# A change to a kernel

A Trainium2 kernel in raw Bass. Each change is traced through the code before it is run; then its result is given, and at the end why.

## The inputs

The reference program's inputs, by name, type and shape:

~~~text
x: float32 [100000, 128]
src: int32 [25000]
dst: int32 [25000]
edge_attr_4: float32 [25000, 4]
edge_attr_8: float32 [25000, 8]
edge_type_8: int32 [25000]
edge_weight: float32 [25000]
node_vec1: float32 [100000, 1]
node_vec1_n2: float32 [100000, 1]
L0_gnn_weight: float32 [128, 128]
L0_gnn_bias: float32 [128]
L1_gnn_W1: float32 [128, 128]
L1_gnn_b1: float32 [128]
L1_gnn_Wg: float32 [128, 128]
L1_gnn_att_src: float32 [1, 4, 32]
L1_gnn_att_dst: float32 [1, 4, 32]
L1_gnn_bias_g: float32 [128]
L1_gnn_W2: float32 [128, 128]
L1_gnn_b2: float32 [128]
L2_gnn_hyperedge_weight: float32 [20000]
L2_gnn_W: float32 [128, 128]
L2_gnn_b: float32 [128]
L3_gnn_w1_s: float32 [32, 32]
L3_gnn_w1_v: float32 [32, 32]
L3_gnn_Wfc1: float32 [8, 64]
L3_gnn_Wfc2: float32 [64, 128]
L3_gnn_w2_s: float32 [2, 32, 32]
L3_gnn_w2_v: float32 [2, 32, 32]
~~~

## The kernel

This version passes the check below. Parts that the changes do not touch are left out, as marked.

~~~python
import math
from contextlib import ExitStack
import concourse.bass as bass
from concourse import mybir
N, E, D = 100000, 25000, 128
M = 20000
H, C = 4, 32
MUL, NSC, HID = 32, 8, 64
P = 128
TILES = math.ceil(E / P)
EP = TILES * P
F = 256
LANES = EP // F
GROUP = 4
NG = TILES // GROUP
GE = GROUP * P
UNROLL = 4
ROW = 132
COL_A, COL_B, COL_HW, COL_DV = 128, 129, 130, 131
SPARE = UNROLL * GROUP * P
TABLE = N + 1 + SPARE
REC = 16
# ... lines 23 to 28 stand in the diff
PER_LANE = N // P
CHUNK = 11
NCHUNK = PER_LANE // CHUNK
LEFT = N - PER_LANE * P
DBUF = 3
SIGN = -2147483648
fp32 = mybir.dt.float32
i32 = mybir.dt.int32
class Group:
    def __init__(self, step, place):
        self.step, self.place = step, place
        self.g = step * UNROLL + place
        self.slot = place % 2
    def use(self, slots=2):
        return self.step * (UNROLL // slots) + self.place // slots
    def before(self, n=1):
# ... lines 45 to 78 left out
    def link(self, ins):
        self.need(self.done(ins))
# ... lines 81 to 98 left out
def build_gnn(nc, x, src, dst, edge_attr_4, edge_attr_8, edge_weight, node_vec1, node_vec1_n2,
# ... lines 100 to 103 left out
    AX = mybir.AxisListType
    rec_raw = nc.dram_tensor("rec_raw", (EP, REC), fp32).ap()
    rec_d = nc.dram_tensor("rec_d", (EP, REC), fp32).ap()
    keys_dram = {k: nc.dram_tensor(f"keys_{k}", (EP + 2,), fp32).ap() for k in ("dst", "clip", "src")}
    he_dram = nc.dram_tensor("he", (EP, D), fp32).ap()
    w_dram = nc.dram_tensor("edge_w", (P, TILES * 2 * D), fp32).ap()
    ctx = ExitStack()
    with ctx:
# ... lines 112 to 115 left out
        bank = [ctx.enter_context(nc.psum_tensor(f"bank{k}", [P, 512], fp32)) for k in range(8)]
        big = sb("big", [P, TILES * ROW])
        work = sb("work", [P, 14000])
        rec = sb("rec", [P, TILES * REC])
        rec_s = sb("rec_s", [P, TILES * 4])
        sc_s = sb("sc_s", [P, TILES * 4])
        sc_d = sb("sc_d", [P, TILES * 4])
        al = sb("al", [P, TILES * H])
        key_col = {k: sb(f"key_{k}", [P, TILES]) for k in ("dst", "clip", "src")}
        cnt_col = sb("cnt_col", [P, TILES])
        steps_down = sb("steps_down", [1, 1], i32)
        wt_col = sb("wt_col", [P, TILES])
        hsc_col = sb("hsc_col", [P, TILES])
        dvis_s = sb("dvis_s", [P, TILES])
        idx = {k: sb(f"idx_{k}", [P, TILES], i32)
               for k in ("e_d", "e_s", "src_d", "dst_d", "add_d", "dst_s", "last_s", "add_s")}
        ident = sb("ident", [P, P])
        pos = sb("pos", [P, F], i32)
# ... lines 134 to 152 left out
        rec_st = big[:, 0:4096]
        src_i, dst_i = big[:, 4096:4352].bitcast(i32), big[:, 4352:4608].bitcast(i32)
        wt_in, at4_in, at8_in = big[:, 4608:4864], big[:, 4864:5888], big[:, 5888:7936]
# ... lines 156 to 158 left out
        key_f, tmp_f = lane_bufs[6], lane_bufs[7]
        tmp_g = big[:, 10240:10496]
        next_i = tmp_g.bitcast(i32)
# ... lines 162 to 168 left out
        zeros = big[:, LB + ROW:LB + ROW + SPARE // P * ROW]
        assert LB + (SPARE // P + 1) * ROW <= TILES * ROW
        hw_last = wv_st[:, 95:96]
        worst = wv_st[:, 94:95]
        SC = 2400
        wk = [work[0:LANES, SC + k * F:SC + (k + 1) * F] for k in range(15)]
        keyl, prevl, nextl, sprev, snext, eqp, eqn, isl = wk[0:8]
        fa, fb, posf, trash = wk[8:12]
        clipl, clprev, clnext = wk[12:15]
        SC += 15 * F
        ends, endz, carry = (work[0:LANES, SC + 4 * k:SC + 4 * k + 4] for k in range(3))
        rows, run = work[0:4, SC + 16:SC + 272], work[0:4, SC + 272:SC + 372]
        SC += 384
        alb, fw, bw, tt4 = (work[0:LANES, SC + k * H * F:SC + (k + 1) * H * F] for k in range(4))
# ... lines 183 to 185 left out
        asked, answered = sem("pe_asked"), sem("pe_answered")
        pads_ready, raw_in, rec_ready, raw_stored = sem("pads_ready"), sem("raw_in"), sem("rec_ready"), sem("raw_stored")
# ... lines 188 to 192 left out
        keys_ready, keys_stored, keys_in = sem("keys_ready"), sem("keys_stored"), sem("keys_in")
        e_ready = sem("sorted_edges_ready")
        recs_ready, recs_stored = sem("recs_ready"), sem("recs_stored")
        exp_asked, exp_done = sem("exp_asked"), sem("exp_done")
        stage = sem("stage_done")
        flag_ready = sem("flag_ready")
# ... lines 199 to 204 left out
        def load_unsorted(eng):
            eng.wait_ge(flag_ready, 1)
# ... lines 207 to 295 left out
        def _(sp):
# ... lines 297 to 321 left out
            sp.dma_start(hw_last, hw[M - 1:M].partition_broadcast(P)).then_inc(dvec_in, 16)
# ... lines 323 to 325 left out
            sp.dma_start(nvh[full:full + 1, 0:rest], hw[full * PER_LANE:M].unsqueeze(0)).then_inc(dvec_in, 16)
# ... lines 327 to 337 left out
            sp.dma_start(left_rows[:, 0:D], x[P * PER_LANE:N, :]).then_inc(left_in, 16)
            sp.dma_start(left_rows[:, COL_A:COL_A + 1], node_vec1[P * PER_LANE:N, :]).then_inc(left_in, 16)
            sp.dma_start(left_rows[:, COL_B:COL_B + 1], node_vec1_n2[P * PER_LANE:N, :]).then_inc(left_in, 16)
            sp.wait_ge(left_sum, 1)
            sp.dma_start(table[P * PER_LANE:N, :], left_rows).then_inc(left_out, 16)
            sp.dma_start(table[N:N + 1, :], zeros[0:1, 0:ROW]).then_inc(left_out, 16)
            sp.dma_start(table[N + 1:TABLE, :].rearrange("(p r) c -> p (r c)", p=P), zeros[:, 0:SPARE // P * ROW]
# ... lines 345 to 374 left out
            def body(G):
                load_keys(sp, G, "clip", S2, "S2")
# ... lines 377 to 398 left out
        def _(pool):
# ... lines 400 to 404 left out
            g_.memset(ident[:, :], 0.0).then_inc(consts_ready, 1)
            g_.iota(pos[:, :], pattern=[[1, F]], base=0, channel_multiplier=F)
# ... lines 407 to 411 left out
            g_.affine_select(out=ident[:, :], in_=ident[:, :], compare_op=ALU.not_equal, fill=1.0, base=0,
                             pattern=[[-1, P]], channel_multiplier=1).then_inc(consts_ready, 1)
            taken = {"gather": 0, "add": 0}
# ... lines 415 to 445 left out
            def adds(name, of, ready=None, ring_=dl4_r):
                def move(G):
# ... lines 448 to 452 left out
                    for k in range(GROUP):
                        g_.indirect_dma_start(table[:, :], bass.IndirectOffsetOnAxis(ap=idxa_r[G.place][:, k:k + 1], axis=0),
                                              ring_[G.place][:, k * ROW:(k + 1) * ROW], None, compute_op=ALU.add
                                              ).then_inc(added.of(G), 16)
                return with_indices("add", of, name, move)
            pool.wait_ge(raw_stored, 16)
            unsorted = load_unsorted(pool)
            with pool.If(unsorted > 0):
                pool.wait_ge(e_ready, 1)
                for_groups(pool, gathers("P1", rec_raw, [idx["e_d"]], R["taken"], REC))
            with pool.If(unsorted < 1):
# ... lines 464 to 466 left out
            for_groups(pool, gathers("P2", rec_d, [idx["e_s"]], R["taken"], REC, done_before=NG))
            stage_end(pool, 1)
            for_groups(pool, gathers("S0", table, [idx["dst_s"]]))
            rows_in.wait_all(pool, "S0")
            for_groups(pool, adds("S0", [idx["add_s"]], ring_=rows_r))
            added.wait_all(pool, "S0")
            stage_end(pool, 2)
            for_groups(pool, gathers("S1", table, [idx["src_d"], idx["dst_d"]], S1["taken"], ring_=rows8_r))
            stage_end(pool, 3)
            stage_end(pool, 4)
            for_groups(pool, adds("S1b", [idx["add_d"]], S1b["kept"]))
            added.wait_all(pool, "S1b")
            stage_end(pool, 5)
            for_groups(pool, gathers("S2", table, [idx["src_d"]], S2["taken"]))
            stage_end(pool, 6)
            take = gathers("S3", he_dram, [idx["last_s"]], S3["sums"], D)
            add = adds("S3", [idx["add_s"]], S3["kept"], dl4h_r)
            def body(G):
                take(G)
                if G.from_(3):
                    add(G.before(3))
            for_groups(pool, body)
            for g in (NG - 3, NG - 2, NG - 1):
                add(group(g))
            added.wait_all(pool, "S3")
            stage_end(pool, 7)
            for_groups(pool, gathers("S4", table, [idx["src_d"]]))
            rows_in.wait_all(pool, "S4")
            for_groups(pool, adds("S4", [idx["add_d"]], ring_=rows_r))
# ... lines 496 to 498 left out
        def _(pe):
            T = nc.tensor
            count = [0]
            def asked_next():
                count[0] += 1
                pe.wait_ge(asked, count[0])
            def flip_blocks(of, cols_of, n_in, width):
                for b in range(2):
                    last = T.transpose(bank[0][0:width, b * n_in:(b + 1) * n_in], cols_of(of, b), ident[0:n_in, 0:n_in])
                last.then_inc(answered, 1)
            lane_blocks = lambda ap, b: ap[:, b * P:(b + 1) * P]
            col_blocks = lambda ap, b: ap[:, b::2]
            def carries(n, row):
                asked_next()
                T.transpose(bank[1][0:n, 0:LANES], ends[:, 0:n], ident[0:LANES, 0:LANES])
                T.transpose(bank[1][0:n, LANES:2 * LANES], endz[:, 0:n], ident[0:LANES, 0:LANES]).then_inc(answered, 1)
                asked_next()
# ... lines 516 to 521 stand in the diff
                T.transpose(bank[0][:, k * P:(k + 1) * P], wts[w][:, :], ident[:, :])
# ... lines 523 to 534 stand in the diff
                asked_next()
# ... lines 536 to 562 stand in the diff
            def sum_tiles(G, S, rhs, lhs, out, ready):
                pe.wait_ge(S["sel"], G.g + 1)
                if ready:
                    pe.wait_ge(S[ready], G.g + 1)
                if G.from_(2):
                    pe.wait_ge(S["chained"], G.g - 1)
                for t in range(GROUP):
                    last = T.matmul(out[:, t * P:(t + 1) * P], lhs[:, t * P:(t + 1) * P], rhs[:, t * P:(t + 1) * P],
                                    start=True, stop=True)
                return last
            def sums(G):
                pe.wait_ge(S0["selw"], G.g + 1)
                sum_tiles(G, S0, selw_r[G.slot], h_r[G.slot], bank[G.slot], "h")
                for t in range(GROUP):
                    last = T.matmul(bank[2 + G.slot][0:1, t * P:(t + 1) * P], small[G.slot][:, 64 + t:65 + t],
                                    sel_r[G.slot][:, t * P:(t + 1) * P], start=True, stop=True)
                last.then_inc(S0["sums"], 1)
            def delta(G):
# ... lines 581 to 583 left out
                for t in range(GROUP):
                    T.matmul(bank[4 + G.slot][:, t * P:(t + 1) * P], uT_r[G.slot][:, t * P:(t + 1) * P],
                             wts["W0"][:, :], start=True, stop=True)
                for t in range(GROUP):
                    last = T.matmul(bank[6 + G.slot][:, t:t + 1], row_r[G.slot][0:1, t * P:(t + 1) * P], one[0:1, 0:1],
# ... lines 589 to 597 left out
            def turn(G):
# ... lines 599 to 601 left out
                for t in range(W8):
                    last = T.transpose(bank[t // 4][:, t % 4 * P:(t % 4 + 1) * P], h8[G.slot][:, t * P:(t + 1) * P], ident[:, :])
                last.then_inc(S1["hT"], 1)
            def first(G):
# ... lines 606 to 608 left out
                for k in range(2):
                    last = T.matmul(bank[2 + k][:, :], wts["W1T"][:, :], hT8[:, k * 512:(k + 1) * 512], start=True, stop=True)
                last.then_inc(S1["xx"], 1)
            def second(G):
# ... lines 613 to 616 left out
                for t in range(GROUP):
                    T.matmul(bank[4][:, t * P:(t + 1) * P], xxT8[:, t * P:(t + 1) * P], wts["WgT"][:, :], start=True, stop=True)
                for t in range(GROUP):
                    o = bank[5][:, t * H:(t + 1) * H]
                    T.matmul(o, xxT8[:, t * P:(t + 1) * P], attw[:, 0:4], start=True, stop=False)
                    last = T.matmul(o, xxT8[:, 512 + t * P:512 + (t + 1) * P], attw[:, 4:8], start=False, stop=True)
# ... lines 623 to 631 left out
            asked_next()
            alc = al[:, :].rearrange("p (t h) -> p t h", h=H)
            for h in range(H):
                for b in range(2):
                    c0 = (h % 2) * F + b * P
                    last = T.transpose(bank[2 + h // 2][0:LANES, c0:c0 + P], alc[:, b::2, h], ident[:, :])
            last.then_inc(answered, 1)
            carries(H, fwd_row)
            carries(H, bwd_row)
            carries(H, fwd_row)
            carries(H, bwd_row)
            asked_next()
            for h in range(H):
                for b in range(2):
                    c0 = (h % 2) * TILES + b * LANES
                    last = T.transpose(bank[2 + h // 2][:, c0:c0 + LANES], tt4[:, h * F + b * P:h * F + (b + 1) * P],
                                       ident[0:LANES, 0:LANES])
            last.then_inc(answered, 1)
# ... lines 650 to 652 left out
            def delta(G):
# ... lines 654 to 656 left out
                for t in range(GROUP):
                    o = bank[4 + G.slot][:, t * P:(t + 1) * P]
                    T.matmul(o, one[0:1, :], negc1[0:1, :], start=True, stop=False)
                    last = T.matmul(o, z_r[G.slot][:, t * P:(t + 1) * P], wts["W2T"][:, :], start=False, stop=True)
# ... lines 661 to 671 left out
            def turn(G):
# ... lines 673 to 675 left out
                for t in range(GROUP):
                    last = T.transpose(bank[4 + G.slot][:, t * P:(t + 1) * P], uT_r[G.slot][:, t * P:(t + 1) * P], ident[:, :])
# ... lines 678 to 688 left out
            def delta(G):
# ... lines 690 to 692 left out
                for t in range(GROUP):
                    last = T.matmul(bank[2][:, t * P:(t + 1) * P], uT_r[G.slot][:, t * P:(t + 1) * P],
                                    wts["L2T"][:, :], start=True, stop=True)
                last.then_inc(S3["delta"], 1)
            def net_in(G):
                pe.wait_ge(S3["at"], G.g + 1)
                for t in range(GROUP):
                    last = T.transpose(bank[3][0:NSC, t * P:(t + 1) * P], small[G.slot][:, t * NSC:(t + 1) * NSC], ident[:, :])
                last.then_inc(S3["atT"], 1)
            def net_mid(G):
                pe.wait_ge(S3["atTs"], G.g + 1)
                T.matmul(bank[5][0:HID, :], fc1[:, :], row_r[0][0:NSC, :], start=True, stop=True).then_inc(S3["fc"], 1)
            def net_out(G):
# ... lines 706 to 708 left out
                for t in range(GROUP):
                    last = T.matmul(bank[6][:, t * P:(t + 1) * P], z_r[0][0:HID, t * P:(t + 1) * P], fc2[:, :],
# ... lines 711 to 722 left out
            def turn(G):
# ... lines 724 to 726 left out
                for t in range(GROUP):
                    last = T.transpose(bank[0][:, t * P:(t + 1) * P], h_r[G.slot][:, t * P:(t + 1) * P], ident[:, :])
                last.then_inc(S4["hT"], 1)
            def linear(G):
# ... lines 731 to 733 left out
                for t in range(GROUP):
                    last = T.matmul(bank[1 + G.slot][:, t * P:(t + 1) * P], hT_s[:, t * P:(t + 1) * P], wts["B1"][:, :],
# ... lines 736 to 770 left out
        def _(act):
# ... lines 772 to 774 left out
            for to, of, c in ((src_i, src, 1), (dst_i, dst, 1), (wt_in, edge_weight, 1)):
                act.dma_start(to[0:full, :], of[0:full * F].rearrange("(q f) -> q f", f=F)).then_inc(raw_in, 16)
                act.dma_start(to[full:full + 1, 0:rest], of[full * F:E].unsqueeze(0)).then_inc(raw_in, 16)
            full, rest = (E - 1) // F, (E - 1) % F
            act.dma_start(next_i[0:full, :], dst[1:full * F + 1].rearrange("(q f) -> q f", f=F)).then_inc(raw_in, 16)
            act.dma_start(next_i[full:full + 1, 0:rest], dst[full * F + 1:E].unsqueeze(0)).then_inc(raw_in, 16)
            full, rest = E // F, E % F
            for to, of, c in ((at4_in, edge_attr_4, 4), (at8_in, edge_attr_8, 8)):
                act.dma_start(to[0:full, :], of[0:full * F, :].rearrange("(q f) c -> q (f c)", f=F)).then_inc(raw_in, 16)
                act.dma_start(to[full:full + 1, 0:rest * c], of[full * F:E, :].rearrange("(q f) c -> q (f c)", q=1)
                              ).then_inc(raw_in, 16)
            act.wait_ge(rec_ready, 1)
            act.dma_start(rec_raw.rearrange("(q f) c -> q (f c)", f=F), rec_st[0:LANES, :]).then_inc(raw_stored, 16)
# ... lines 788 to 795 left out
            unsorted = load_unsorted(act)
# ... lines 797 to 803 left out
            def exchange_keys(which, n_keys, n_done):
                act.wait_ge(keys_ready, n_keys)
# ... lines 806 to 811 left out
            def neighbours(which, n):
                k = keys_dram[which]
                act.dma_start(prevl, k[0:EP].rearrange("(q f) -> q f", f=F)).then_inc(keys_in, 16)
                act.dma_start(nextl, k[2:EP + 2].rearrange("(q f) -> q f", f=F)).then_inc(keys_in, 16)
                act.wait_ge(keys_in, 32 * n)
# ... lines 817 to 819 left out
            act.wait_ge(recs_ready, 1)
# ... lines 821 to 847 left out
            def weigh(G):
                act.wait_ge(S0["sel"], G.g + 1)
                w4 = cols4(rec_s, G, 16)
                for t in range(GROUP):
                    c = slice(t * P, (t + 1) * P)
                    last = S_.mul(selw_r[G.slot][:, c], sel_r[G.slot][:, c], w4[:, 4 * t + R_W:4 * t + R_W + 1])
# ... lines 854 to 899 left out
            act.dma_start(keyl, keys_dram["dst"][1:EP + 1].rearrange("(q f) -> q f", f=F)).then_inc(keys_in, 16)
            neighbours_again = keys_dram["dst"]
            act.dma_start(prevl, neighbours_again[0:EP].rearrange("(q f) -> q f", f=F)).then_inc(keys_in, 16)
            act.dma_start(nextl, neighbours_again[2:EP + 2].rearrange("(q f) -> q f", f=F)).then_inc(keys_in, 16)
            act.wait_ge(keys_in, 32 * 2 + 48)
# ... lines 905 to 956 left out
            def attrs(G):
                if G.from_(2):
                    act.wait_ge(S3["atT"], G.g - 1)
                S_.copy(small[G.slot][:, 0:GROUP * NSC].rearrange("p (t c) -> p t c", c=NSC),
                       cols4(rec, G, GROUP * REC).rearrange("p (t c) -> p t c", c=REC)[:, :, R_A8:R_A8 + NSC]
# ... lines 962 to 1012 left out
        def _(dve):
            V = nc.vector
            order = Order(dve, vec)
            link, done, need = order.link, order.done, order.need
            count = [0]
            def ask(ins):
                count[0] += 1
                ins.then_inc(asked, 1)
                dve.wait_ge(answered, count[0])
            link(V.memset(src_i, N))
            link(V.memset(dst_i, N))
            link(V.memset(next_i, N))
            link(V.memset(wt_in, 0.0))
# ... lines 1026 to 1032 stand in the diff
            ask(V.tensor_copy(wts["lbgB"][:, :], lbg.broadcast_to([P, P])))
            link(V.tensor_copy(attw[:, :], bank[1][:, 0:8]))
            for k, w in enumerate(("W1T", "WgT", "L2T")):
                b = {"W1T": 0, "WgT": 1, "L2T": 3}[w]
                link(V.tensor_copy(wts[w][:, :], bank[0][:, b * P:(b + 1) * P]))
            ask(V.tensor_copy(wts["W2T"][:, :], bank[0][:, 2 * P:3 * P]))
            link(V.tensor_scalar(negc1[:, :], bank[1][0:1, 128:256], -1.0, None, ALU.mult))
            link(V.tensor_tensor(wts["K1"][:, :], wts["K1"][:, :], bank[1][:, 128:256], ALU.add))
            link(V.tensor_tensor(wts["K1"][:, :], wts["K1"][:, :], wts["K2"][:, :], ALU.add))
            link(V.tensor_tensor(wts["C"][:, :], wts["C"][:, :], wts["K1"][:, :], ALU.add))
            link(V.tensor_scalar(wts["B1"][:, :], wts["B1"][:, :], 1.0 / math.sqrt(MUL), None, ALU.mult))
            out_scale = 1.0 / math.sqrt(2.0 * MUL) / math.sqrt(16.0)
            for k, b in enumerate(("B2a", "B2b")):
                link(V.tensor_scalar(wts[b][0:32, 0:32], wts[b][0:32, 0:32],
                                     out_scale if k == 0 else out_scale / math.sqrt(3.0), None, ALU.mult))
                for a in range(3):
# ... lines 1049 to 1066 stand in the diff
            link(V.tensor_tensor(gray, gray, pos[:, :], ALU.bitwise_xor))
            def to_int(ap):
                return ap.bitcast(i32)
            def turn_signs(k):
                of, by = (pos[:, :], 30) if k == 0 else (gray, 31 - k)
                link(V.tensor_scalar(flip, of, by, SIGN, ALU.logical_shift_left, ALU.bitwise_and))
                link(V.tensor_tensor(to_int(sort_b[0]), to_int(sort_b[0]), flip, ALU.bitwise_xor))
            def step(bufs, b, dist, ask_pe=False):
                x_ = bufs[b].rearrange("p (n two d) -> p n two d", two=2, d=dist)
                y_ = bufs[1 - b].rearrange("p (n two d) -> p n two d", two=2, d=dist)
                done(V.tensor_tensor(y_[:, :, 0, :], x_[:, :, 0, :], x_[:, :, 1, :], ALU.min))
                ins = V.tensor_tensor(y_[:, :, 1, :], x_[:, :, 0, :], x_[:, :, 1, :], ALU.max)
                if ask_pe:
# ... lines 1080 to 1086 stand in the diff
                link(V.tensor_scalar(m_i, tmp_f, float(LEAST), None, ALU.add))
                link(V.scalar_tensor_tensor(to_int(sort_b[0]), m_i, LOG, pos[:, :], ALU.logical_shift_left, ALU.bitwise_or))
                link(V.tensor_scalar(m_i, kf, float(MID), None, ALU.is_lt))
                link(V.scalar_tensor_tensor(to_int(sort_b[0]), m_i, 31, to_int(sort_b[0]), ALU.logical_shift_left, ALU.bitwise_or))
                turn_signs(0)
                for k in range(1, LOG + 1):
                    b = 0
                    if k <= 8:
                        dists = [1 << j for j in range(k - 1, -1, -1)]
# ... lines 1096 to 1101 stand in the diff
                        for_ask = V.tensor_copy(sort_a[1][:, 0:1], sort_b[0][:, 0:1])
                        ask(for_ask)
                        link(V.tensor_copy(sort_a[0].rearrange("p (q b) -> p b q", b=2),
                                           bank[0][:, 0:F].rearrange("p (b q) -> p b q", b=2)))
                        a = 0
                        for j in range(k - 1, 7, -1):
                            step(sort_a, a, (1 << j) // P, ask_pe=(j == 8))
# ... lines 1109 to 1116 stand in the diff
                ask(V.tensor_copy(sort_a[1][:, 0:1], sort_b[0][:, 0:1]))
                link(V.tensor_copy(sort_a[0].rearrange("p (q b) -> p b q", b=2),
                                   bank[0][:, 0:F].rearrange("p (b q) -> p b q", b=2)))
            def unpack(edge_idx, n):
                link(V.tensor_scalar(to_int(tmp_g)[:, 0:TILES], to_int(sort_a[0])[:, 0:TILES], (1 << LOG) - 1, None,
                                     ALU.bitwise_and))
                V.tensor_scalar(edge_idx[:, :], to_int(tmp_g)[:, 0:TILES], float(EP - 1), None, ALU.min).then_inc(e_ready, 1)
                s_i = to_int(sort_b[0])[0:LANES, :]
                link(V.tensor_scalar(to_int(tmp_f)[0:LANES, :], s_i, LOG, 0xffff, ALU.logical_shift_right, ALU.bitwise_and))
                link(V.tensor_scalar(fa, to_int(tmp_f)[0:LANES, :], float(-LEAST), None, ALU.add))
                link(V.tensor_scalar(to_int(tmp_f)[0:LANES, :], s_i, 31, None, ALU.logical_shift_right))
                link(V.tensor_scalar(fb, to_int(tmp_f)[0:LANES, :], -2.0, 1.0, ALU.mult, ALU.add))
                link(V.tensor_tensor(fa, fa, fb, ALU.mult))
                V.tensor_scalar(keyl, fa, float(MID), None, ALU.add).then_inc(keys_ready, 1)
                dve.wait_ge(keys_ready, n)
            def to_cols(ins, out, dt_copy=True):
                ask(ins)
                link(V.tensor_copy(out.rearrange("p (q b) -> p b q", b=2),
                                   bank[0][:, 0:TILES].rearrange("p (b q) -> p b q", b=2)))
            def run_flags(k_, p_, n_):
                done(V.tensor_tensor(sprev, k_, p_, ALU.is_equal))
                done(V.tensor_tensor(snext, k_, n_, ALU.is_equal))
                done(V.tensor_scalar(eqp, k_, p_[:, 0:1], None, ALU.is_equal))
                done(V.tensor_scalar(eqn, k_, n_[:, F - 1:F], None, ALU.is_equal))
                link(V.tensor_tensor(isl, k_, n_, ALU.not_equal))
            def carries(n, first, ends_of, z_of, op1, op0, initial, forward):
                link(V.tensor_copy(ends[:, 0:n], ends_of))
                ask(V.tensor_copy(endz[:, 0:n], z_of.broadcast_to([LANES, n])))
                done(V.memset(run[0:n, :], initial))
                link(V.tensor_copy(rows[0:n, 0:2 * LANES], bank[1][0:n, 0:2 * LANES]))
                if forward:
                    ask(V.tensor_tensor_scan(run[0:n, 1:LANES + 1], rows[0:n, LANES:2 * LANES], rows[0:n, 0:LANES],
                                             initial, op0, op1))
                else:
                    ask(V.tensor_tensor_scan(run[0:n, LANES - 1::-1], rows[0:n, 2 * LANES - 1:LANES - 1:-1],
                                             rows[0:n, LANES - 1::-1], initial, op0, op1))
                link(V.tensor_copy(carry[:, 0:n], bank[1][0:LANES, 256:256 + n]))
# ... lines 1154 to 1157 left out
            def run_sums(v, out, n):
                for h in range(n):
                    last = V.tensor_tensor_scan(head(out, h), sprev, head(v, h), 0.0, ALU.mult, ALU.add)
                    done(last)
                need(order.off)
                carries(n, 0, ends_of(out, n, F - 1), eqp[:, F - 1:F], ALU.add, ALU.mult, 0.0, True)
                for h in range(n):
                    done(V.scalar_tensor_tensor(head(out, h), eqp, carry[:, h:h + 1], head(out, h), ALU.mult, ALU.add))
                need(order.off)
            def spread_last(v, out, n):
                for h in range(n):
                    done(V.tensor_tensor_scan(head(out, h)[:, ::-1], snext[:, ::-1], head(v, h)[:, ::-1], 0.0,
                                              ALU.mult, ALU.add))
                need(order.off)
                carries(n, 0, ends_of(out, n, 0), eqn[:, 0:1], ALU.add, ALU.mult, 0.0, False)
                for h in range(n):
                    done(V.scalar_tensor_tensor(head(out, h), eqn, carry[:, h:h + 1], head(out, h), ALU.mult, ALU.add))
                need(order.off)
            def targets(add_idx):
                link(V.tensor_tensor(fa, keyl, trash, ALU.subtract))
                link(V.tensor_tensor(fa, fa, isl, ALU.mult))
                to_cols(V.tensor_tensor(fa, fa, trash, ALU.add), add_idx[:, :])
# ... lines 1180 to 1183 left out
            chunks = [0]
            def dense_chunks(n):
                for k in range(chunks[0], min(chunks[0] + n, NCHUNK)):
                    d_ = dense[k % DBUF]
                    r = slice(k * CHUNK, (k + 1) * CHUNK)
                    dve.wait_ge(dense_in[k % DBUF], 16 * (k // DBUF + 1))
                    V.tensor_copy(d_[:, :, COL_A], nv1[:, r])
                    V.tensor_copy(d_[:, :, COL_B], nv2[:, r])
                    V.tensor_copy(d_[:, :, COL_HW], nvh[:, r])
                    V.tensor_tensor(d_[:, :, 0:D], d_[:, :, 0:D], over(wts["C"][:, :], CHUNK), ALU.add).then_inc(dense_sum, 1)
                chunks[0] = min(chunks[0] + n, NCHUNK)
            def dense_rest():
                dense_chunks(NCHUNK)
                dve.wait_ge(left_in, 48)
                done(V.tensor_copy(left_rows[:, COL_HW:COL_HW + 1], hw_last[0:LEFT, :]))
                done(V.memset(left_rows[:, COL_DV:COL_DV + 1], 0.0))
                done(V.tensor_copy(zeros[0:1, COL_HW:COL_HW + 1], hw_last[0:1, :]))
                V.tensor_tensor(left_rows[:, 0:D], left_rows[:, 0:D], wts["C"][0:LEFT, :], ALU.add).then_inc(left_sum, 1)
# ... lines 1202 to 1208 stand in the diff
                link_, order.off = order.off, start
                V.tensor_copy(keyl, key_f[0:LANES, :]).then_inc(keys_ready, 1)
                dve.wait_ge(keys_ready, 1)
                dve.sem_inc(e_ready, 1)
                dve.sem_inc(asked, count[0] - start_asked)
# ... lines 1214 to 1254 stand in the diff
                dense_rest()
            with dve.If(unsorted > 0):
                dve.sem_inc(vec, order.off - start)
            to_cols(V.tensor_copy(fb, keyl), key_col["src"][:, :])
            dve.wait_ge(keys_in, 64)
            run_flags(keyl, prevl, nextl)
            targets(idx["add_s"])
            dve.wait_ge(R["taken"], 2 * NG)
            rs = rec_s[:, :].rearrange("p (t c) -> p t c", c=4)
            link(V.tensor_copy(idx["dst_s"][:, :], rs[:, :, R_DST]))
            link(V.tensor_copy(idx["last_s"][:, :], rs[:, :, R_LAST]))
            stage_end(dve, 1)
# ... lines 1267 to 1277 left out
            def scales(G, S, tiles, weight=None):
# ... lines 1279 to 1281 left out
                if weight is not None:
                    link(V.tensor_tensor(s[:, 0:tiles], s[:, 0:tiles], weight, ALU.mult))
                V.scalar_tensor_tensor(s[:, 8:8 + tiles], s[:, 80:80 + 2 * tiles:2], -1.0, s[:, 0:tiles],
                                       ALU.mult, ALU.mult).then_inc(S["norm"], 1)
            def matrices(G, S, which, name):
# ... lines 1287 to 1289 left out
                done(V.tensor_tensor(t4(sel_r[G.slot]), here, wide(cols4(key_col[which], G)), ALU.is_equal))
                V.tensor_tensor(t4(ind_r[G.slot]), here, wide(k[:, 0:GE:P]), ALU.is_equal).then_inc(S["sel"], 1)
            def chain(G, S, banks, ring_, free, first=(), lag=2):
# ... lines 1293 to 1295 left out
                for t in range(GROUP):
                    for k, b in enumerate(banks):
# ... lines 1298 to 1304 left out
                        ins = V.scalar_tensor_tensor(ring_[G.slot][:, o + t * P:o + (t + 1) * P],
                                                     ind_r[G.slot][:, t * P:(t + 1) * P], before,
                                                     b[:, t * P:(t + 1) * P], ALU.mult, ALU.add)
# ... lines 1308 to 1325 left out
            def chains(G):
# ... lines 1327 to 1329 left out
                for t in range(GROUP):
# ... lines 1331 to 1337 left out
                    done(V.scalar_tensor_tensor(row_r[G.slot][0:1, c], ind_r[G.slot][0:1, c], d0,
                                                bank[2 + G.slot][0:1, c], ALU.mult, ALU.add))
                    ins = V.scalar_tensor_tensor(uT_r[G.slot][:, c], ind_r[G.slot][:, c], u0, bank[G.slot][:, c],
                                                 ALU.mult, ALU.add)
# ... lines 1342 to 1357 left out
            def logits(G):
# ... lines 1359 to 1361 left out
                V.scalar_tensor_tensor(cols4(al, G, 16), small[G.slot][:, 112:128], 0.2, small[G.slot][:, 112:128],
                                       ALU.mult, ALU.max).then_inc(S1["logits"], 1)
# ... lines 1364 to 1386 left out
            link(V.tensor_scalar(hsc_col[:, :], key_col["dst"][:, :], float(M), None, ALU.is_lt))
            link(V.tensor_tensor(wt_col[:, :], wt_col[:, :], hsc_col[:, :], ALU.mult))
            link(V.tensor_scalar(hsc_col[:, :], cnt_col[:, :], 1.0, None, ALU.max))
            link(V.reciprocal(hsc_col[:, :], hsc_col[:, :]))
            link(V.tensor_tensor(hsc_col[:, :], hsc_col[:, :], d4[:, :, 2], ALU.mult))
            link(V.tensor_tensor(rec3[:, :, R_A4:R_A4 + 4], rec3[:, :, R_A4:R_A4 + 4], wide(s4[:, :, 0], 4), ALU.mult))
            stage_end(dve, 3)
            dve.wait_ge(keys_in, 64 + 48)
            run_flags(keyl, prevl, nextl)
            ask(V.tensor_copy(fb, keyl))
            for k in range(2):
                done(V.tensor_copy(alb[:, 512 * k:512 * (k + 1)], bank[2 + k][0:LANES, :]))
            need(order.off)
            link(V.tensor_scalar(fa, sprev, 1.0, BIG_NUM, ALU.subtract, ALU.mult))
            link(V.tensor_scalar(fb, eqp, 1.0, BIG_NUM, ALU.subtract, ALU.mult))
            for h in range(H):
                done(V.tensor_tensor_scan(head(fw, h), fa, head(alb, h), -BIG_NUM, ALU.add, ALU.max))
            need(order.off)
            carries(H, 0, ends_of(fw, H, F - 1), fb[:, F - 1:F], ALU.max, ALU.add, -BIG_NUM, True)
            for h in range(H):
                done(V.scalar_tensor_tensor(head(fw, h), fb, carry[:, h:h + 1], head(fw, h), ALU.add, ALU.max))
            need(order.off)
            h4 = lambda ap: ap.rearrange("p (h f) -> p h f", h=H)
            link(V.tensor_tensor(h4(fw), h4(fw), over(isl, H), ALU.mult))
            spread_last(fw, bw, H)
            V.tensor_tensor(alb, alb, bw, ALU.subtract).then_inc(exp_asked, 1)
            dve.wait_ge(exp_done, 1)
            run_sums(alb, fw, H)
            link(V.tensor_tensor(h4(fw), h4(fw), over(isl, H), ALU.mult))
            spread_last(fw, bw, H)
            link(V.tensor_scalar(bw, bw, 1e-16, None, ALU.add))
            link(V.reciprocal(bw, bw))
            ask(V.tensor_tensor(tt4, alb, bw, ALU.mult))
            alc = al[:, :].rearrange("p (q b h) -> p h b q", b=2, h=H)
            for h in range(H):
                c0 = (h % 2) * TILES
                link(V.tensor_copy(alc[:, h], bank[2 + h // 2][:, c0:c0 + TILES].rearrange("p (b q) -> p b q", b=2)))
# ... lines 1424 to 1504 left out
            def features(G):
# ... lines 1506 to 1517 left out
                V.tensor_tensor(f[:, :, 0:4, :], e_[:, :, 0:32].unsqueeze(2).broadcast_to([P, GROUP, 4, MUL]),
                                w[:, :, 0:4, :], ALU.mult).then_inc(S4["feat"], 1)
# ... lines 1520 to 1554 left out
~~~

## The check

Each version is built for the chip and then run in the instruction-level simulator with its race detector on. The run must end, and the outputs must be finite and agree with the reference within bounds. A version can fail by a data race, a semaphore race, a deadlock, NaN or inf, wrong values, a read of memory that it has not written, or a refusal by the build. The simulator fills memory that was never written with NaN and refuses most reads of bytes that still belong to an earlier tile. The race detector takes semaphore waits and drains, with what follows from them, as order. Queue order serves between TensorE's matmuls and transposes, except in the row-tile case below; on another engine it does not order a compute instruction's write after an earlier compute instruction's read, whatever the distance. It also counts as data races, when nothing orders them, two engines on one PSUM bank and 32-partition quadrant, reads included; two matmuls from different row tiles of one tiling mode into one bank and quadrant; and two Pool instructions in which different Q7 cores both read or both write the same 16 partitions, the cores being counted from each operand's start partition. A wait on an engine's compute instruction covers its earlier compute instructions. Most reads of SBUF or PSUM bytes last written under another tensor's name are refused, padding included.

## Change 1, to the kernel above

~~~diff
--- before.py
+++ after.py
@@ -23,6 +23,7 @@
 R_SRC, R_DST, R_W, R_LAST, R_A4, R_A8 = 0, 1, 2, 3, 4, 8
 LOG = 15
 MID = N // 2
+RUNS_AT = 12
 LEAST = 256
 BIG_NUM = 1.0e30
 EPS = 1e-5
@@ -516,6 +517,8 @@
                 T.transpose(bank[1][0:LANES, 256:256 + n], row[0:n, :], ident[0:n, 0:n]).then_inc(answered, 1)
             fwd_row, bwd_row = run[:, 0:LANES], run[:, 1:LANES + 1]
             pe.wait_ge(consts_ready, 2)
+            asked_next()
+            T.matmul(bank[1][0:1, 0:P], worst, ident[:, :], start=True, stop=True).then_inc(answered, 1)
             pe.wait_ge(weights_in, 16 * N_WEIGHTS)
             asked_next()
             for k, w in enumerate(("W1", "Wg", "W2", "L2")):
@@ -523,12 +526,13 @@
             T.matmul(bank[1][:, 0:8], wts["Wg"][:, :], att[:, :], start=True, stop=True).then_inc(answered, 1)
             asked_next()
             T.matmul(bank[1][:, 128:256], wts["lbgB"][:, :], wts["W2T"][:, :], start=True, stop=True).then_inc(answered, 1)
-            def sort_transposes():
+            def sort_transposes(between=lambda k: None):
                 for k in range(9, LOG + 1):
                     asked_next()
                     flip_blocks(sort_b[0], lane_blocks, P, P)
                     asked_next()
                     flip_blocks(sort_a[(k - 8) % 2], col_blocks, P, P)
+                    between(k)
                 asked_next()
                 flip_blocks(sort_b[0], lane_blocks, P, P)
             def to_cols(ap):
@@ -536,27 +540,28 @@
                 for b in range(2):
                     last = T.transpose(bank[0][:, b * LANES:(b + 1) * LANES], ap[:, b * P:(b + 1) * P], ident[0:LANES, 0:LANES])
                 last.then_inc(answered, 1)
-            asked_next()
-            T.matmul(bank[1][0:1, 0:P], worst, ident[:, :], start=True, stop=True).then_inc(answered, 1)
             unsorted = load_unsorted(pe)
             before = count[0]
             with pe.If(unsorted > 0):
                 sort_transposes()
             with pe.If(unsorted < 1):
+                pe.wait_ge(asked, count[0])
                 pe.sem_inc(answered, count[0] - before)
             to_cols(keyl)
-            to_cols(fa)
-            to_cols(clipl)
-            carries(1, bwd_row)
-            to_cols(fb)
-            carries(1, fwd_row)
-            to_cols(fa)
             asked_next()
             for b in range(2):
                 last = T.transpose(bank[0][0:LANES, b * P:(b + 1) * P],
                                    rec[:, :].rearrange("p (t c) -> p t c", c=REC)[:, b::2, R_SRC], ident[:, :])
             last.then_inc(answered, 1)
-            sort_transposes()
+            def runs_by_dst(k):
+                if k == RUNS_AT:
+                    to_cols(fa)
+                    to_cols(clipl)
+                    carries(1, bwd_row)
+                    to_cols(fb)
+                    carries(1, fwd_row)
+                    to_cols(fa)
+            sort_transposes(runs_by_dst)
             to_cols(keyl)
             to_cols(fa)
             stage_end(pe, 1)
@@ -1026,7 +1031,19 @@
             link(V.memset(at4_in, 0.0))
             link(V.memset(at8_in, 0.0))
             V.memset(zeros, 0.0).then_inc(pads_ready, 1)
+            dve.wait_ge(raw_in, 16 * 12)
             dve.wait_ge(consts_ready, 2)
+            r16 = rec_st.rearrange("p (f c) -> p f c", c=REC)
+            link(V.tensor_copy(r16[:, :, R_SRC], src_i))
+            link(V.tensor_copy(r16[:, :, R_DST], dst_i))
+            link(V.tensor_copy(r16[:, :, R_W], wt_in))
+            link(V.memset(r16[:, :, R_LAST], 0.0))
+            link(V.tensor_copy(r16[:, :, R_A4:R_A4 + 4], at4_in.rearrange("p (f c) -> p f c", c=4)))
+            V.tensor_copy(r16[:, :, R_A8:R_A8 + 8], at8_in.rearrange("p (f c) -> p f c", c=8)).then_inc(rec_ready, 1)
+            link(V.tensor_copy(key_f, dst_i))
+            link(V.tensor_tensor(tmp_f, key_f, next_i, ALU.is_gt))
+            ask(V.tensor_reduce(worst, tmp_f, AX.X, ALU.max))
+            V.tensor_reduce(steps_down[:, :], bank[1][0:1, 0:P], AX.X, ALU.max).then_inc(flag_ready, 1)
             dve.wait_ge(weights_in, 16 * N_WEIGHTS)
             bg, lbg = cols[:, 1:2], cols[:, 2:3]
             link(V.scalar_tensor_tensor(lbg, bg, 0.01, bg, ALU.mult, ALU.max))
@@ -1049,18 +1066,6 @@
                     r = slice(32 + 32 * a, 64 + 32 * a)
                     link(V.tensor_scalar(wts[b][r, 32 + a:P:3], wv_st[r, 32 * k:32 * k + 32], out_scale, None, ALU.mult))
             link(V.tensor_scalar(fc2[:, :], fc2[:, :], 1.0 / math.sqrt(HID), None, ALU.mult))
-            dve.wait_ge(raw_in, 16 * 12)
-            r16 = rec_st.rearrange("p (f c) -> p f c", c=REC)
-            link(V.tensor_copy(r16[:, :, R_SRC], src_i))
-            link(V.tensor_copy(r16[:, :, R_DST], dst_i))
-            link(V.tensor_copy(r16[:, :, R_W], wt_in))
-            link(V.memset(r16[:, :, R_LAST], 0.0))
-            link(V.tensor_copy(r16[:, :, R_A4:R_A4 + 4], at4_in.rearrange("p (f c) -> p f c", c=4)))
-            V.tensor_copy(r16[:, :, R_A8:R_A8 + 8], at8_in.rearrange("p (f c) -> p f c", c=8)).then_inc(rec_ready, 1)
-            link(V.tensor_copy(key_f, dst_i))
-            link(V.tensor_tensor(tmp_f, key_f, next_i, ALU.is_gt))
-            ask(V.tensor_reduce(worst, tmp_f, AX.X, ALU.max))
-            V.tensor_reduce(steps_down[:, :], bank[1][0:1, 0:P], AX.X, ALU.max).then_inc(flag_ready, 1)
             dve.wait_ge(dvec_in, 48)
             V.tensor_copy(nvh, hw_last.broadcast_to([P, PER_LANE])).then_inc(dense_ready, 1)
             link(V.tensor_scalar(gray, pos[:, :], 1, None, ALU.logical_shift_right))
@@ -1080,7 +1085,7 @@
                     ask(ins)
                 else:
                     link(ins)
-            def sort(kf, between=lambda k: None):
+            def sort(kf, pause, between=lambda k: None):
                 m_i = to_int(tmp_g)
                 link(V.tensor_scalar(tmp_f, kf, float(-MID), None, ALU.add))
                 link(V.scalar_tensor_tensor(tmp_f, tmp_f, -1.0, tmp_f, ALU.mult, ALU.max))
@@ -1096,6 +1101,8 @@
                         for d_ in dists:
                             step(sort_b, b, d_)
                             b = 1 - b
+                        if k >= 4:
+                            pause()
                         if b:
                             link(V.tensor_copy(sort_b[0], sort_b[1]))
                     else:
@@ -1109,8 +1116,11 @@
                             a = 1 - a
                         link(V.tensor_copy(sort_b[0], bank[0][:, 0:F]))
                         for j in range(7, -1, -1):
+                            if j in (7, 3):
+                                pause()
                             step(sort_b, b, 1 << j)
                             b = 1 - b
+                        pause()
                     if k < LOG:
                         turn_signs(k)
                     between(k)
@@ -1202,7 +1212,7 @@
             unsorted = load_unsorted(dve)
             start, start_asked = order.off, count[0]
             with dve.If(unsorted > 0):
-                sort(key_f, lambda k: dense_chunks(0 if k <= 8 else 3))
+                sort(key_f, lambda: dense_chunks(1))
                 unpack(idx["e_d"], 1)
                 dense_rest()
             with dve.If(unsorted < 1):
@@ -1214,41 +1224,43 @@
                 dve.sem_inc(vec, link_ - start)
                 order.off = link_
             to_cols(V.tensor_copy(fb, keyl), key_col["dst"][:, :])
-            dve.wait_ge(keys_in, 32)
-            run_flags(keyl, prevl, nextl)
-            link(V.tensor_scalar(to_int(posf), pos[0:LANES, :], SPARE - 1, None, ALU.bitwise_and))
-            link(V.tensor_scalar(trash, to_int(posf), float(N + 1), None, ALU.add))
-            link(V.tensor_copy(posf, pos[0:LANES, :]))
-            targets(idx["add_d"])
-            link(V.tensor_scalar(clprev, prevl, float(M - 1), None, ALU.min))
-            link(V.tensor_scalar(clnext, nextl, float(M - 1), None, ALU.min))
-            V.tensor_scalar(clipl, keyl, float(M - 1), None, ALU.min).then_inc(keys_ready, 1)
-            dve.wait_ge(keys_ready, 2)
-            to_cols(V.tensor_copy(fb, clipl), key_col["clip"][:, :])
-            run_flags(clipl, clprev, clnext)
-            link(V.tensor_tensor(fa, posf, isl, ALU.mult))
-            spread_last(fa, fb, 1)
             rec3 = rec[:, :].rearrange("p (t c) -> p t c", c=REC)
             dve.wait_ge(R["taken"], NG)
-            ask(V.tensor_copy(fa, fb))
-            V.tensor_copy(rec3[:, :, R_LAST].rearrange("p (q b) -> p b q", b=2),
-                          bank[0][:, 0:TILES].rearrange("p (b q) -> p b q", b=2)).then_inc(recs_ready, 1)
-            dve.wait_ge(recs_ready, 1)
-            link(V.tensor_scalar(fb, keyl, float(M), None, ALU.is_lt))
-            run_sums(fb, fa, 1)
-            to_cols(V.tensor_copy(clnext, fa), cnt_col[:, :])
-            link(V.tensor_copy(idx["src_d"][:, :], rec3[:, :, R_SRC]))
-            link(V.tensor_copy(idx["dst_d"][:, :], rec3[:, :, R_DST]))
             done(V.memset(key_f, float(N)))
             ask(V.memset(tmp_g[:, 0:1], 0.0))
             link(V.tensor_copy(key_f[0:LANES, :], bank[0][0:LANES, 0:F]))
+            chunks[0] = 0
+            def pause():
+                with dve.If(unsorted < 1):
+                    dense_chunks(1)
+            def runs_by_dst(k):
+                if k != RUNS_AT:
+                    return
+                dve.wait_ge(keys_in, 32)
+                run_flags(keyl, prevl, nextl)
+                link(V.tensor_scalar(to_int(posf), pos[0:LANES, :], SPARE - 1, None, ALU.bitwise_and))
+                link(V.tensor_scalar(trash, to_int(posf), float(N + 1), None, ALU.add))
+                link(V.tensor_copy(posf, pos[0:LANES, :]))
+                targets(idx["add_d"])
+                link(V.tensor_scalar(clprev, prevl, float(M - 1), None, ALU.min))
+                link(V.tensor_scalar(clnext, nextl, float(M - 1), None, ALU.min))
+                V.tensor_scalar(clipl, keyl, float(M - 1), None, ALU.min).then_inc(keys_ready, 1)
+                dve.wait_ge(keys_ready, 2)
+                to_cols(V.tensor_copy(fb, clipl), key_col["clip"][:, :])
+                run_flags(clipl, clprev, clnext)
+                link(V.tensor_tensor(fa, posf, isl, ALU.mult))
+                spread_last(fa, fb, 1)
+                ask(V.tensor_copy(fa, fb))
+                V.tensor_copy(rec3[:, :, R_LAST].rearrange("p (q b) -> p b q", b=2),
+                              bank[0][:, 0:TILES].rearrange("p (b q) -> p b q", b=2)).then_inc(recs_ready, 1)
+                dve.wait_ge(recs_ready, 1)
+                link(V.tensor_scalar(fb, keyl, float(M), None, ALU.is_lt))
+                run_sums(fb, fa, 1)
+                to_cols(V.tensor_copy(clnext, fa), cnt_col[:, :])
+                link(V.tensor_copy(idx["src_d"][:, :], rec3[:, :, R_SRC]))
+                link(V.tensor_copy(idx["dst_d"][:, :], rec3[:, :, R_DST]))
+            sort(key_f, pause, runs_by_dst)
             dve.wait_ge(keys_stored, 96)
-            chunks[0] = 0
-            def dense_between(k):
-                if k > 9:
-                    with dve.If(unsorted < 1):
-                        dense_chunks(3)
-            sort(key_f, dense_between)
             unpack(idx["e_s"], 3)
             start = order.off
             with dve.If(unsorted < 1):
~~~

### Trace

1. The hunks in order.
 - `RUNS_AT = 12` is new.
 - PE answers the `worst` matmul (bank 1, row 0, columns 0:128) before the weight transposes.
 - `sort_transposes` takes a hook. The skipped branch gains `pe.wait_ge(asked, count[0])`. Five `to_cols` and `carries` groups move into the second sort at k 12.
 - DVE builds `rec_st`, `key_f`, `worst` and `steps_down` before `wait_ge(weights_in, ...)`.
 - `sort` takes `pause`, which handles one dense chunk at a time.
 - The first sort uses the pause directly. The dst run work moves into the second sort, and `keys_stored` is awaited after that sort.

2. Constants. TILES is 196, EP 25088, LANES 98, NG 49. PER_LANE is 781, NCHUNK 71 and LEFT 32.

3. Moved raw work: are its inputs ready? ACT issues 3 x 2 loads, then 2, then 2 x 2. That is 12 DMAs, and `wait_ge(raw_in, 16 * 12)` matches. The last copy into `r16` raises `rec_ready`. `dst_i` and `next_i` are covered by the same wait, and `key_f` is linked before `is_gt` reads it.

4. `worst` is `wv_st[:, 94:95]`, now written before `weights_in` is awaited. Could a weight DMA write that column? The printed reads of `wv_st` cover only columns `32 * k` to `32 * k + 31` for k 0 and 1, thus 0:64. The load of `wv_st` is left out. Nothing printed puts a weight in column 94, but this is the least covered access. PE reads `worst` and `ident` after `consts_ready` 2 and the first ask, so both are written by then.

5. Bank 1 after the flag: PE writes row 0, `answered` becomes 1, and DVE reduces it into `steps_down` with `flag_ready`. PE's next bank 1 write is the matmul into columns 0:8, after `asked` 2. That ask is the `lbgB` copy, issued behind the reduce, and a wait on an engine's compute instruction covers its earlier compute instructions. The Trainium skill's PSUM page calls for guarding by bank and quadrant, and this wait does that.

6. Ask order at the start: DVE asks for `worst`, `lbgB`, then `W2T`. PE answers `worst`, the transposes with `Wg`, then the `lbgB` matmul. So `count` is 3 on both sides.

7. Skipped first sort. It holds 7 x 2 + 1 = 15 asks, so PE's count goes 3 to 18. Since the flag is now raised before the weight work, could PE's `sem_inc(answered, 15)` satisfy DVE's wait for 3 while the matmul still runs? PE first waits `asked` >= 18. DVE adds its 15 only in its own skipped branch, after it has waited `answered` 3. The early fill is impossible, because the added line closes it. Could this wait hang? Before its `sem_inc(asked, ...)`, DVE waits only `flag_ready` and its own `keys_ready` 1 on the printed lines. No cycle.

8. Asks after that branch. DVE: `to_cols` of `fb` (PE reads `keyl`, the same values), then `ask(V.memset(tmp_g...))` (PE transposes R_SRC), then sort. PE has the same two and then `sort_transposes(runs_by_dst)`. In both, k 9, 10, 11 and 12 take two asks each. DVE calls `between(12)` after `turn_signs(12)`, and no ask lies between the second flip and that call.

9. Inside the hook. DVE: `targets` 1, clip 1, `spread_last` 2, `ask(fa)` 1, `run_sums` 2, `clnext` 1, total 8. PE: 1, 1, 2, 1, 2, 1, total 8, with `bwd_row` first and `fwd_row` second, as the directions need. Then k 13, 14, 15 and the final flip follow. Pairing holds.

10. Is sort state lost in the hook? At `between(12)` the live data is `sort_b[0]`: the eight steps from j 7 to 0 return b to 0, and `turn_signs` is linked. The hook writes `wk` slices of `work`, the `ends` group, `run`, `rows`, `rec`, `key_col["clip"]`, `cnt_col`, the index columns and banks 0 and 1. Bank 0 was already copied to `sort_b[0]`. `key_f`, `tmp_f` and `tmp_g` are not used by the hook. The exact places of `sort_a`, `sort_b`, `gray` and `flip` are left out. `trash` in `wk` has to survive the same sort in the passing code for `targets(idx["add_s"])`, so the sort's own writes cannot reach that slice.

11. After the hook, bank 0 is next written at k 13. The last read of bank 0 is the linked copy into `cnt_col`, before the k 13 ask, so no bank conflict arises.

12. Key semaphores. `keys_ready` is 1 from the dst keys, 2 at `clipl` in the hook, and 3 in `unpack`. ACT's neighbour loads for src must wait for the third keys, so `keys_in` 32 at k 12 can be met only by the dst loads. `keyl` is rewritten only in `unpack(idx["e_s"], 3)`, which stands behind `wait_ge(keys_stored, 96)`; moving that wait past the sort exposes nothing, because sort does not write `keyl` or `clipl`. Bodies of the exchange are left out.

13. `recs_ready` now comes at k 12. ACT waits for it after the dst and clip key exchanges, and DVE needs nothing from ACT between the clip wait (its own semaphore) and `recs_ready`. Pool's P2 additionally needs the sorted indices, which come later. No circle appears. R_LAST is written after `R["taken"]` NG and after PE's R_SRC transposes were answered.

14. Early `key_f` overwrite: its last readers are the first sort or the `keyl` copy. The former is linked and the latter awaited by `keys_ready` 1. `tmp_g` was read by `unpack` before linked work. Both are ordered.

15. Pauses: k 4 to 8 give 5, and k 9 to 15 give three each (j 7, j 3, end), so 26 chunks. First: k=0 slot 0, wait 16. Middle: k=13 slot 1, wait 16 x 5. Last: k=25 slot 1, wait 16 x 9. `dense_rest` does 26 to 70; chunk 70 is slot 1, wait 16 x 24. `chunks[0] = 0` resets the trace count for the exclusive branch. Each branch handles 71 exactly once.

16. Does a pause break linked order? `dense_chunks` uses neither `done` nor `link`, so the `vec` totals are equal whether the If is taken or not. The steps on both sides are linked. In `k >= 4`, the pause precedes `if b`, which touches only sort buffers. The dense copies write columns 128, 129, 130 and the add 0:128, all disjoint, and `dense_sum` sits on the last.

17. Dense input data: `nvh` is refilled after `dense_ready`, and that copy still follows the raw and weight work. The wait for the refill is among left-out lines. No removed line holds it, so chunk 0 at k 4 instead of k 9 loses no printed wait.

18. Forecast: no fault follows from the printed lines. The riskiest access is the early `worst` write beside the weight DMAs, closed only by the printed use of columns 0:64. The riskiest semaphore is `answered` in the skipped branch, closed by `pe.wait_ge(asked, count[0])`. The version is expected to pass.

Verdict before the run: it passes the check (chance of passing: 80 in 100).

### Result

The version passed the check.

## Why change 1 passed

A near version failed with a semaphore race:

~~~text
SemaphoreRace: PE (I-3503) increments semaphore 104:pe_answered from 3 to 18 and is not ordered after DVE (I-7062)'s wait for it >= 3, which can be met by PE (I-3441) (incremented it to 3) and also by this update: on hardware the wait may pass after either.
~~~

From that version to this one:

~~~diff
--- before.py
+++ after.py
@@ -546,4 +546,5 @@
                 sort_transposes()
             with pe.If(unsorted < 1):
+                pe.wait_ge(asked, count[0])
                 pe.sem_inc(answered, count[0] - before)
             to_cols(keyl)
~~~

The easiest place to break was PE's skipped branch. The old code raised `flag_ready` after the third ask was answered, because `worst` was that ask. PE could therefore pass the flag only once DVE had waited for `answered` 3.

The change makes `worst` the first ask, so `flag_ready` now shows only that `answered` 1 was met. Asks 2 and 3 still lie between the flag and the branch. PE's `pe.sem_inc(answered, count[0] - before)` adds 15, taking the count from 3 to 18. The flag alone no longer places that after DVE's wait for 3.

The near version lacks only `pe.wait_ge(asked, count[0])`. Its message names exactly this: PE (I-3503) raises `pe_answered` from 3 to 18 and is not ordered after DVE (I-7062)'s wait for 3, which PE (I-3441) was meant to meet.

With the line, PE waits for `asked` 18. DVE reaches 18 only through `dve.sem_inc(asked, count[0] - start_asked)`, which follows its wait for 3.

The deciding rule, from the check and the message, is that an increment able to meet a wait that did not count it must be ordered after that wait or after the increments the wait counted. The PSUM page of the Trainium skill adds that a sequencer-only increment can fire while an earlier matmul is in flight. A wrong result on the chip without the line is therefore possible; it was not run.

The trace in hindsight. Step 7 decided it and reached the real cause.

False in step 1: "Five `to_cols` and `carries` groups". Six calls move, four `to_cols` and two `carries`, as step 9 counts them.

False in step 4: that the printed reads of `wv_st` cover only columns 0:64. `hw_last` is `wv_st[:, 95:96]` and is also read; its load writes column 95, not column 94 of `worst`.

False words in step 7: "DVE waits only `flag_ready` and its own `keys_ready` 1". DVE also has the printed `dve.wait_ge(weights_in, 16 * N_WEIGHTS)` and `dve.wait_ge(dvec_in, 48)` on the way. No printed line makes either depend on PE.

False in step 12: "`keyl` is rewritten only in `unpack(idx["e_s"], 3)`". ACT later reloads `keyl` from `keys_dram["dst"]`.

False in step 17 for the second sort: "instead of k 9". `if k > 9` began at k 10; k 9 held only for the first sort.

Steps 4, 10, 12, 13 and 17 rested partly on left-out loads, buffer places and ACT code. The pass settles those doubts for the simulator's runs only.

To carry over. When a flag is raised earlier than some ask and answer pairs, check each bulk `sem_inc` that stands in for a skipped branch: it must still be ordered after the partner's last wait on that semaphore or after the increments that wait counted, by a wait or an explicit drain of its own if the flag used to give that order.
